# A change to a kernel

A Trainium2 kernel in raw Bass. Each change is traced through the code before it is run; then its result is given, and at the end why.

## The inputs

The reference program's inputs, by name, type and shape:

~~~text
x: float32 [128, 64, 128]
ctx_1024: float32 [128, 64, 128]
mask_BxSxS2_bf1: bool [128, 64, 64]
g_xattn: float32 [4]
g_ffn: float32 [4]
L0_xattn_Wq: float32 [128, 1024]
L0_xattn_Wk: float32 [128, 1024]
L0_xattn_Wv: float32 [128, 1024]
L0_xattn_Wo: float32 [1024, 128]
L0_ffn_W_sw: float32 [128, 8]
L0_ffn_b_sw: float32 [8]
L0_ffn_W1: float32 [8, 128, 512]
L0_ffn_b1: float32 [8, 512]
L0_ffn_W2: float32 [8, 512, 128]
L0_ffn_b2: float32 [8, 128]
L1_xattn_wq: float32 [128, 128]
L1_xattn_bq: float32 [128]
L1_xattn_wk: float32 [128, 128]
L1_xattn_bk: float32 [128]
L1_xattn_wv: float32 [128, 128]
L1_xattn_bv: float32 [128]
L1_xattn_wo: float32 [128, 128]
L1_xattn_bo: float32 [128]
L1_ffn_w1: float32 [512, 128]
L1_ffn_b1: float32 [512]
L1_ffn_w2: float32 [128, 512]
L1_ffn_b2: float32 [128]
L2_xattn_Wq: float32 [128, 128]
L2_xattn_bq: float32 [128]
L2_xattn_Wk: float32 [128, 128]
L2_xattn_bk: float32 [128]
L2_xattn_Wv: float32 [128, 128]
L2_xattn_bv: float32 [128]
L2_xattn_Wo: float32 [128, 128]
L2_xattn_bo: float32 [128]
L2_ffn_router_kernel_DE: float32 [128, 8]
L2_ffn_kernel_gating_EDF: float32 [8, 128, 256]
L2_ffn_kernel_up_EDF: float32 [8, 128, 256]
L2_ffn_kernel_down_EFD: float32 [8, 256, 128]
L3_xattn_Wq: float32 [128, 128]
L3_xattn_bq: float32 [128]
L3_xattn_Wk: float32 [128, 128]
L3_xattn_bk: float32 [128]
L3_xattn_Wv: float32 [128, 128]
L3_xattn_bv: float32 [128]
L3_xattn_Wo: float32 [128, 128]
L3_xattn_bo: float32 [128]
L3_ffn_Wg: float32 [128, 8]
L3_ffn_W1: float32 [8, 128, 512]
L3_ffn_b1: float32 [8, 512]
L3_ffn_W2: float32 [8, 512, 128]
L3_ffn_b2: float32 [8, 128]
~~~

## The kernel

This version passes the check below. Parts that the changes do not touch are left out, as marked.

~~~python
from contextlib import ExitStack
import numpy as np
import concourse.bass as bass
from concourse import mybir
P = 128
ALU = mybir.AluOpType
ACT = mybir.ActivationFunctionType
F32 = mybir.dt.float32
BF16 = mybir.dt.bfloat16
U8 = mybir.dt.uint8
I32 = mybir.dt.int32
U32 = mybir.dt.uint32
AX = mybir.AxisListType
BATCH, SEQ, D = 128, 64, 128
# ... lines 15 to 19 left out
FF = 512
# ... lines 21 to 54 left out
    def par(self, s, buffers=2):
        return (self.t - s) % buffers
# ... lines 57 to 90 left out
    def sb(self, name, shape, dt=F32):
        return self.ctx.enter_context(self.nc.sbuf_tensor(f"{self.name}_{name}", shape, dt))
# ... lines 93 to 101 left out
        ph = Phase(nc, ctx, "setup")
# ... lines 103 to 122 left out
class Head:
    def __init__(self, ph, g, rows, ks, own):
        self.g, self.rows, self.ks, self.own = g, rows, ks, own
        self.got = ph.sb("got", [P, 2, ks, 2, D])
        self.term = ph.sb("term", [P, 2, 2, D])
        self.arrived = [ph.sem(f"arrived{k}") for k in range(2)]
        self.terms_done, self.partly, self.combined = ph.sems("terms_done partly combined")
    def gather(self, nc, pool, t, s, ready, count):
        g = self.g
        for k in range(self.ks):
            for tile in range(2):
                col = t.item(s) * 2 + tile
                pool.wait_ge(ready, count)
                wait(pool, self.terms_done, t.done(s + 2))
                pool.indirect_dma_start(self.got[:, t.par(s), k, tile, :], None, self.rows,
                                        bass.IndirectOffsetOnAxis(ap=g.get[k][:, col:col + 1], axis=0),
                                        bounds_check=self.rows.shape[0] - 1, oob_is_err=False).then_inc(self.arrived[t.par(s)], 16)
    def combine(self, nc, pool, t, s, ready, count):
        g, par, n = self.g, t.par(s), t.done(s)
        tiles = slice(t.item(s) * 2, t.item(s) * 2 + 2)
# ... lines 143 to 147 left out
        for k in range(2):
            last = nc.gpsimd.tensor_tensor(self.term[:, k, :, :], others[k], g.weight[k][:, tiles].unsqueeze(2).broadcast_to([P, 2, D]),
# ... lines 150 to 153 left out
        nc.gpsimd.tensor_tensor(self.term[:, 0, :, :], self.term[:, 0, :, :], self.term[:, 1, :, :], ALU.add).then_inc(self.partly, 1)
        pool.wait_ge(ready, count)
        wait(pool, self.partly, n)
        nc.gpsimd.tensor_tensor(xs, xs, self.term[:, 0, :, :], ALU.add).then_inc(self.combined, 1)
class Router:
# ... lines 159 to 171 left out
        self.chosen, self.before, self.of_batch = ph.sb("chosen", wide, BF16), ph.sb("before", [P, EXPERTS], BF16), ph.sb("of_batch", [P, EXPERTS])
# ... lines 173 to 182 left out
        self.ph, self.steps = ph, {}
# ... lines 184 to 207 left out
        g, par, k = self.g, t.par(s), self.tiles
# ... lines 209 to 235 left out
    def count(self, nc, pe, t, s, bank):
# ... lines 237 to 242 left out
        return nc.tensor.matmul(bank[:, 0:n], ones, self.before[:, :].unsqueeze(1).broadcast_to([P, BATCH_TILES, EXPERTS]),
# ... lines 244 to 262 left out
    def dve(self, nc, dve, t, s, updated, n_updated, read, n_read):
        g, k, V = self.g, self.tiles, nc.vector
# ... lines 265 to 270 left out
        def over(a):
            return a.unsqueeze(1).broadcast_to([P, BATCH_TILES, EXPERTS])
        def over_experts(a):
            return a.unsqueeze(2).broadcast_to([P, BATCH_TILES, EXPERTS])
# ... lines 275 to 337 left out
        if t.live(s + 1):
            dve.wait_ge(self.w_in, self.loads)
            wait(dve, self.rstd_done, n1)
            for tile in range(k):
                last = V.tensor_scalar(
                    g.xn[:, t.item(s + 1) * k + tile, :], g.x[:, t.item(s + 1) * k + tile, :],
                    self.mv[:, t.par(s + 1), tile, 0:1], self.rstd[:, t.par(s + 1), tile:tile + 1], ALU.subtract, ALU.mult)
            last.then_inc(self.xn_done, 1)
    def chain(self, count, name):
        at = [0]
        def link():
            at[0] += 1
            key = (name, at[0])
            if key not in self.steps:
                self.steps[key] = self.ph.sem(f"{name}{at[0]}")
            return self.steps[key], count
        return link
def beats(t, first, n):
    return max(0, min(t - first + 1, n))
def attention_split(nc, g, name, gate_col, wq, bq, wk, bk, wv, bv, wo, bo, kind, mask=None, head=None, router=None):
    ITEMS = TILES // 2
    SCALE = float(1.0 / np.sqrt(np.float32(8)))
    HIDE = float(2.0 ** 100)
    folded, stable = kind == "masked", kind == "stable"
    STAT, NORM, TURN, PROJ = 1, 2, 3, 4
    SCORE, PROB, OUT, STREAM = (5, 6, 7, 8) if stable else (5, 7, 8, 9)
    SLOTS_QK, SLOTS_CTX = 4, 8
    LAST = STREAM + 1
    with ExitStack() as ctx:
        ph = Phase(nc, ctx, name)
        head = head and Head(ph, g, *head)
        tail = router and Router(ph, g, *router, 2)
        wq_s, wk_s, wv_s = ph.sb("wq", [P, D]), ph.sb("wk", [P, D]), ph.sb("wv", [P, D])
        wo_s = ph.sb("wo", [P, 2, D]) if folded else ph.sb("wo", [P, D])
        bq_s, bk_s, bq_scaled = ph.sb("bq", [P, 1]), ph.sb("bk", [P, 1]), ph.sb("bq_scaled", [P, 1])
        bk_masked = ph.sb("bk_masked", [P, 4])
        bv_s, bv_three, bo_s = ph.sb("bv", [P, 1]), ph.sb("bv_three", [P, 3]), ph.sb("bo", [1, D])
        bias, bias_rest = ph.sb("bias", [3, 2, D]), ph.sb("bias_rest", [3, 2, D])
        bias_part, bias_rows = ph.sb("bias_part", [3, 3, 2, D], BF16), ph.sb("bias_rows", [3, 2, D], BF16)
        minus_ones = ph.sb("minus_ones", [P, 64], BF16)
        ctx_t = ph.sb("ctx_t", [P, SLOTS_CTX, 256])
        st, mv = ph.sb("st", [P, 2, 2, 6]), ph.sb("mv", [P, 2, 2, 2])
        var_eps, rstd = ph.sb("var_eps", [P, 2, 2]), ph.sb("rstd", [P, 2, 2])
        xn, xn_t = ph.sb("xn", [P, 2, 2, D]), ph.sb("xn_t", [P, 2, 256])
# ... lines 382 to 388 stand in the diff
            top, rest = ph.sb("top", [P, 4, 8]), ph.sb("top_rest", [P, 4, 8])
            split, top_d = ph.sb("split", [P, 4, 4, 8], BF16), ph.sb("top_d", [P, 2, 8, P], BF16)
        recip, ctx_out = ph.sb("recip", [P, 2, 16]), ph.sb("ctx_out", [P, 2, 2, D])
        ctx_out_t = None if folded else ph.sb("ctx_out_t", [P, 2, 2, 2, 64])
        if mask is not None:
            mask_raw = ph.sb("mask_raw", [P, 2, TILES, 64], U8)
            hide = ph.sb("hide", [P, 2, TILES, 64], BF16)
        X, Z = ph.ps("X", [P, 4, 512]), ph.ps("Z", [P, 4, 512])
        QK = X[:, 0, :] if stable else Z[:, 0, :]
        XV = Z[:, 1, :]
        TOP, RANKS, TURNED = X[:, 0, 0:P], X[:, 3 if stable else 0, 256:384], X[:, 3 if folded else 2, :]
        WO = X[:, 1:3, 0:P] if folded else X[:, 1, 0:256].rearrange("p (t d) -> p t d", t=2)
        (weights_in, cleared, widened, bias_filled, bias_copied, bias_chained, ready, hidden, stats_part, stats_done, eps_done, rstd_done, xn_done, xv_filled, xv_drained, qk_filled, q_ready, qk_drained,
         s_filled, top_done, hi_done, rest_done, mid_done, split_done, top_filled, diag_done, p_filled, relu_done, plus_done, log_done, prob_done,
         o_filled, recip_done, o_drained, turned_filled, turned_drained, wo_filled, wo_drained, ranks_filled, ranks_drained) = ph.sems(
            "weights_in cleared widened bias_filled bias_copied bias_chained ready hidden stats_part stats_done eps_done rstd_done xn_done xv_filled xv_drained qk_filled q_ready qk_drained "
            "s_filled top_done hi_done rest_done mid_done split_done top_filled diag_done p_filled relu_done plus_done log_done prob_done "
            "o_filled recip_done o_drained turned_filled turned_drained wo_filled wo_drained ranks_filled ranks_drained")
        ctx_in = [ph.sem(f"ctx_in{k}") for k in range(SLOTS_CTX)]
        q_masked = [ph.sem(f"q_masked{k}") for k in range(SLOTS_QK)]
        block = ctx.enter_context(nc.Block())
        ident = g.const[:, C_IDENT:C_IDENT + P]
        ones_bf = g.const_bf[0:3, C_ONES:C_ONES + P]
        LOADED = 16 * (8 + 3 * folded)
        T0 = LAST
        DEPTH = LAST + 6 if tail else LAST
        XV_BEATS, TURNED_FROM = ITEMS + PROB - TURN, T0 + 2 if folded else OUT
        TURNED_BEATS = (ITEMS + (T0 + 2 if tail else OUT)) - TURNED_FROM
        RANKS_BEATS = ITEMS + 1
        def turns(t):
            return (not folded and t.live(OUT)) or (tail and t.live(T0 + 2))
        def ranks(t):
            return tail and (t.live(T0 + 3) or tail.batch(t, T0 + 4))
        def reused(t, s, slots):
            return 16 * ((t.t - s) // slots + 1) if t.t >= s else 0
        @block.sync
        def _(sp):
            sp.dma_start(wq_s[:, :], wq).then_inc(weights_in, 16)
            sp.dma_start(wk_s[:, :], wk).then_inc(weights_in, 16)
            sp.dma_start(wv_s[:, :], wv).then_inc(weights_in, 16)
            sp.dma_start(bq_s[:, :], bq).then_inc(weights_in, 16)
            sp.dma_start(bk_s[:, :], bk).then_inc(weights_in, 16)
            if folded:
                sp.dma_start(bias[:, 0, :], bv.partition_broadcast(3)).then_inc(weights_in, 16)
                sp.dma_start(bias[:, 1, :], bo.partition_broadcast(3)).then_inc(weights_in, 16)
# ... lines 434 to 436 left out
                    sp.dma_start(mask_raw[:, h, :, :], mask[h]).then_inc(weights_in, 16)
            else:
                sp.dma_start(bv_s[:, :], bv.unsqueeze(1)).then_inc(weights_in, 16)
                sp.dma_start(bo_s[:, :], bo.unsqueeze(0)).then_inc(weights_in, 16)
                sp.dma_start(wo_s[:, :], wo).then_inc(weights_in, 16)
            if tail:
                tail.load(sp)
            sp.wait_ge(cleared, 1)
            def step(t):
                if t.live(2):
                    wait(sp, xv_filled, beats(t.t - 10 + PROB, TURN, XV_BEATS) if t.t >= 10 else 0)
                    slot = t.par(2, SLOTS_CTX)
                    sp.dma_start(ctx_t[:, slot, :], g.ctx_t[:, t.item(2) * 256:t.item(2) * 256 + 256]).then_inc(ctx_in[slot], 16)
                if t.live(PROJ):
                    slot, before = t.par(PROJ, SLOTS_QK), PROJ + SLOTS_QK
                    wait(sp, qk_drained if stable else q_ready, t.done(PROJ))
                    wait(sp, p_filled, t.done(before))
                    for j in range(4):
                        sp.dma_start(q_m[j:P:4, slot, j, :], q_t[j:P:4, slot, :]).then_inc(q_masked[slot], 16)
            for t in range(2, ITEMS + PROJ):
                step(Step(sp, ITEMS, t))
        @block.gpsimd
        def _(pool):
            nc.gpsimd.memset(q_m[:, :, :, :], 0.0).then_inc(cleared, 1)
            if folded:
                pool.wait_ge(weights_in, LOADED)
                nc.gpsimd.tensor_scalar(hide[:, 1, :, :], mask_raw[:, 1, :, :], HIDE, -HIDE, ALU.mult, ALU.add).then_inc(hidden, 1)
            def step(t):
                if t.live(NORM):
                    pool.wait_ge(ready, 1)
                    wait(pool, stats_done, t.done(NORM))
                    nc.gpsimd.tensor_tensor(var_eps[:, t.par(NORM), :], mv[:, t.par(NORM), :, 1], g.eps[:, 0:2], ALU.add).then_inc(eps_done, 1)
                    pool.wait_ge(ready, 1)
                    wait(pool, eps_done, t.done(NORM))
                    nc.gpsimd.tensor_tensor(rstd[:, t.par(NORM), :], var_eps[:, t.par(NORM), :], g.neg_half[:, 0:2],
                                            ALU.pow).then_inc(rstd_done, 1)
                if head and t.live(1):
                    head.combine(nc, pool, t, 1, ready, 1)
                if head and t.live(0):
                    head.gather(nc, pool, t, 0, ready, 1)
                if tail:
                    tail.pool(nc, pool, t, T0)
            pipeline(pool, ITEMS, T0 + tail.depth() if tail else NORM + 1, step)
            if tail:
                tail.finish(pool, ITEMS)
# ... lines 482 to 488 stand in the diff
            dve.wait_ge(weights_in, LOADED)
            V.tensor_scalar(bq_scaled[:, :], bq_s[:, :], SCALE, None, ALU.mult)
            V.tensor_tensor(bk_masked[:, :], g.const[:, C_JMASK:C_JMASK + 4], bk_s[:, :].broadcast_to([P, 4]), ALU.mult)
            if not folded:
                V.tensor_copy(bv_three[:, :], bv_s[:, :].broadcast_to([P, 3])).then_inc(widened, 1)
                dve.wait_ge(bias_filled, 1)
                V.memset(bias[:, 0, :], 0.0)
                V.tensor_copy(bias[:, 1, :], X[0:3, 1, 0:D]).then_inc(bias_copied, 1)
                dve.wait_ge(bias_copied, 1)
            V.tensor_copy(bias_part[:, 0, :, :], bias[:, :, :]).then_inc(bias_chained, 1)
            dve.wait_ge(bias_chained, 1)
            V.tensor_tensor(bias_rest[:, :, :], bias[:, :, :], bias_part[:, 0, :, :], ALU.subtract).then_inc(bias_chained, 1)
            dve.wait_ge(bias_chained, 2)
            V.tensor_copy(bias_part[:, 1, :, :], bias_rest[:, :, :]).then_inc(bias_chained, 1)
            dve.wait_ge(bias_chained, 3)
            V.tensor_tensor(bias_part[:, 2, :, :], bias_rest[:, :, :], bias_part[:, 1, :, :], ALU.subtract).then_inc(bias_chained, 1)
            dve.wait_ge(bias_chained, 4)
            V.tensor_scalar(bias[:, :, :], bias_part[:, 0, :, :], g.const[0:3, C_IDENT:C_IDENT + 1], None, ALU.mult).then_inc(bias_chained, 1)
            dve.wait_ge(bias_chained, 5)
            V.scalar_tensor_tensor(bias_rest[:, :, :], bias_part[:, 1, :, :], g.const[0:3, C_IDENT + 1:C_IDENT + 2], bias[:, :, :],
                                   ALU.mult, ALU.add).then_inc(bias_chained, 1)
            dve.wait_ge(bias_chained, 6)
            V.scalar_tensor_tensor(bias_rows[:, :, :], bias_part[:, 2, :, :], g.const[0:3, C_IDENT + 2:C_IDENT + 3], bias_rest[:, :, :],
                                   ALU.mult, ALU.add).then_inc(ready, 1)
            if folded:
                V.tensor_scalar(hide[:, 0, :, :], mask_raw[:, 0, :, :], HIDE, -HIDE, ALU.mult, ALU.add).then_inc(hidden, 1)
            if tail:
                tail.prepare(nc, dve)
            def normalise(t):
                dve.wait_ge(ready, 1)
                wait(dve, rstd_done, t.done(NORM))
                wait(dve, xv_filled, beats(t.t - 1, TURN, XV_BEATS))
                for tile in range(2):
                    last = V.tensor_scalar(xn[:, t.par(NORM), tile, :], g.x[:, t.item(NORM) * 2 + tile, :],
                                           mv[:, t.par(NORM), tile, 0:1], rstd[:, t.par(NORM), tile:tile + 1], ALU.subtract, ALU.mult)
                last.then_inc(xn_done, 1)
            def step(t):
                n = t.done(SCORE)
                if t.live(SCORE) and not stable:
                    dve.wait_ge(ready, 1)
                    wait(dve, s_filled, n)
                    V.tensor_reduce(top[:, :, :].rearrange("p r a -> p (r a)"), X[:, :, :].rearrange("p r (a k) -> p (r a) k", k=64),
                                    AX.X, ALU.max).then_inc(top_done, 1)
                    dve.wait_ge(ready, 1)
                    wait(dve, top_done, n)
                    wait(dve, top_filled, t.done(SCORE + 1))
                    V.tensor_copy(split[:, :, 0, :], top[:, :, :]).then_inc(hi_done, 1)
                    dve.wait_ge(ready, 1)
                    wait(dve, hi_done, n)
                    V.tensor_tensor(rest[:, :, :], top[:, :, :], split[:, :, 0, :], ALU.subtract).then_inc(rest_done, 1)
                    dve.wait_ge(ready, 1)
                    wait(dve, rest_done, n)
                    V.tensor_copy(split[:, :, 1, :], rest[:, :, :]).then_inc(mid_done, 1)
                    dve.wait_ge(ready, 1)
                    wait(dve, mid_done, n)
                    V.tensor_tensor(split[:, :, 2, :], rest[:, :, :], split[:, :, 1, :], ALU.subtract).then_inc(split_done, 1)
                if t.live(PROB) and stable:
                    for r in range(4):
                        dve.wait_ge(ready, 1)
                        wait(dve, relu_done, 4 * t.done(PROB) - 3 + r)
# ... lines 549 to 555 stand in the diff
                    dve.wait_ge(ready, 1)
                    wait(dve, recip_done, t.done(OUT))
                    if folded:
# ... lines 559 to 568 stand in the diff
                    wait(dve, p_filled, t.done(SCORE + 2))
                    V.tensor_tensor(top_d[:, t.par(SCORE), :, :], TOP.unsqueeze(1).broadcast_to([P, 8, P]),
                                    g.const[:, C_AMASK:C_AMASK + 8].unsqueeze(2).broadcast_to([P, 8, P]), ALU.mult).then_inc(diag_done, 1)
                if t.live(STREAM):
                    dve.wait_ge(ready, 1)
                    wait(dve, wo_filled, t.done(STREAM))
                    xs = g.x[:, t.item(STREAM) * 2:t.item(STREAM) * 2 + 2, :]
                    V.scalar_tensor_tensor(xs, WO, g.gate[:, gate_col:gate_col + 1], xs,
                                           ALU.mult, ALU.add).then_inc(wo_drained, 1)
                if t.live(NORM):
                    normalise(t)
                if t.live(STAT):
                    if head:
                        dve.wait_ge(ready, 1)
                        wait(dve, head.combined, t.done(STAT))
                    for tile in range(2):
                        last = V.bn_stats(st[:, t.par(STAT), tile, :], g.x[:, t.item(STAT) * 2 + tile, :])
                    last.then_inc(stats_part, 1)
                    dve.wait_ge(ready, 1)
                    wait(dve, stats_part, t.done(STAT))
                    for tile in range(2):
                        last = V.bn_aggr(mv[:, t.par(STAT), tile, :], st[:, t.par(STAT), tile, :])
                    last.then_inc(stats_done, 1)
                if tail:
                    if ranks(t):
                        dve.wait_ge(ready, 1)
                        wait(dve, ranks_filled, beats(t.t, T0 + 3, RANKS_BEATS))
                        if tail.batch(t, T0 + 4):
                            last = tail.read_counts(nc, RANKS[:, 64:128])
                        if t.live(T0 + 3):
                            last = tail.read_scores(nc, t, T0, RANKS[:, 0:16])
                        last.then_inc(ranks_drained, 1)
                    tail.dve(nc, dve, t, T0, wo_drained, t.done(T0), ranks_drained, beats(t.t, T0 + 3, RANKS_BEATS))
            for t in range(ITEMS + DEPTH - 1):
                step(Step(dve, ITEMS, t))
            if tail:
                tail.totals(nc, dve, ITEMS)
        @block.scalar
        def _(act):
            if stable:
                nc.scalar.preload_act_table_set("natural_log_exp_and_others")
            def step(t):
                n = t.done(PROB)
                if t.live(PROB):
                    for r in range(4):
                        act.wait_ge(ready, 1)
                        wait(act, p_filled, n)
                        wait(act, o_filled, t.done(PROB + 2))
                        if stable:
                            nc.scalar.activation(soft[:, t.par(PROB), r, :], Z[:, r, :], ACT.Relu, scale=-1.0).then_inc(relu_done, 1)
                        else:
                            nc.scalar.activation(prob_t[:, t.par(PROB), r, :], Z[:, r, :], ACT.Exp).then_inc(prob_done, 1)
                if t.live(PROJ):
                    act.wait_ge(ready, 1)
                    wait(act, qk_filled, t.done(PROJ))
                    wait(act, p_filled, t.done(PROJ + SLOTS_QK))
                    nc.scalar.activation(k_t[:, t.par(PROJ, SLOTS_QK), :], QK[:, 256:512], ACT.Identity, bias=bk_s[:, :])
                    last = nc.scalar.activation(q_t[:, t.par(PROJ, SLOTS_QK), :], QK[:, 0:256], ACT.Identity, bias=bq_scaled[:, :], scale=SCALE)
                    if not stable:
                        last.then_inc(q_ready, 1)
                        for j in range(4):
                            last = nc.scalar.activation(k_m[:, t.par(PROJ, SLOTS_QK), j, :], QK[:, 256:512], ACT.Identity,
                                                        bias=bk_masked[:, j:j + 1], scale=g.const[:, C_JMASK + j:C_JMASK + j + 1])
                    last.then_inc(qk_drained, 1)
                if t.live(PROB) and stable:
                    sf = soft[:, t.par(PROB), :, :].rearrange("p r n -> p (r n)")
                    act.wait_ge(ready, 1)
                    wait(act, relu_done, 4 * n)
                    nc.scalar.activation(sf, sf, ACT.Ln, bias=g.const[:, C_ONES:C_ONES + 1]).then_inc(log_done, 1)
                if t.live(TURN) or t.live(PROB):
                    act.wait_ge(ready, 1)
                    wait(act, xv_filled, beats(t.t, TURN, XV_BEATS))
# ... lines 641 to 647 stand in the diff
                    wait(act, log_done, n)
                    nc.scalar.activation(sf, sf, ACT.Exp, scale=-1.0).then_inc(prob_done, 1)
                if turns(t):
                    act.wait_ge(ready, 1)
                    wait(act, turned_filled, beats(t.t, TURNED_FROM, TURNED_BEATS))
                    if not folded and t.live(OUT):
                        last = nc.scalar.copy(ctx_out_t[:, t.par(OUT), :, :, :].rearrange("p t b q -> p b t q"),
                                              TURNED[:, 0:256].rearrange("p (b t q) -> p b t q", b=2, t=2))
                    if tail and t.live(T0 + 2):
                        last = nc.scalar.copy(tail.xn_t[:, t.par(T0 + 2), :, :], TURNED[:, 256:512].rearrange("p (k n) -> p k n", n=P))
                    last.then_inc(turned_drained, 1)
            for t in range(ITEMS + DEPTH - 1):
                step(Step(act, ITEMS, t))
        @block.tensor
        def _(pe):
            if not folded:
                pe.wait_ge(weights_in, LOADED)
                pe.wait_ge(widened, 1)
                nc.tensor.matmul(X[0:3, 1, 0:D], bv_three[:, :], wo_s[:, :], start=True, stop=False)
                nc.tensor.matmul(X[0:3, 1, 0:D], g.const[0:1, C_ONES:C_ONES + 3], bo_s[:, :], start=False, stop=True).then_inc(bias_filled, 1)
            def scores_read(t):
                if not stable:
                    wait(pe, top_done, t.done(SCORE))
            def bank_read(t, r):
                if stable:
                    wait(pe, plus_done, 4 * t.done(PROB) - 3 + r)
                else:
                    wait(pe, prob_done, 4 * t.done(PROB) - 3 + r)
            def step(t):
                if t.live(PROB):
                    slot = t.par(PROB, SLOTS_QK)
                    pe.wait_ge(ready, 1)
                    wait(pe, q_masked[slot], 4 * reused(t, PROB, SLOTS_QK))
                    if stable:
                        wait(pe, plus_done, 4 * t.done(PROB + 1))
                    else:
                        wait(pe, diag_done, t.done(PROB))
                        wait(pe, qk_drained, t.done(PROJ + 1))
                    wait(pe, xv_drained, beats(t.t - 1, TURN, XV_BEATS))
                    wait(pe, o_drained, t.done(OUT + 1))
                    if not stable:
                        for tile in range(2):
                            for b in range(2):
                                for r in range(4):
                                    rows = slice(32 * r, 32 * r + 32)
                                    nc.tensor.matmul(Z[64 * b:64 * b + 64, r, 256 * tile:256 * tile + 256], minus_ones[rows, :],
                                                     top_d[rows, t.par(PROB), 4 * tile:4 * tile + 4, 64 * b:64 * b + 64],
                                                     start=tile == 0, stop=False)
                    for tile in range(2):
                        for b in range(2):
                            for r in range(4):
                                rows = slice(32 * r, 32 * r + 32)
                                seq = slice(128 * tile + 64 * b, 128 * tile + 64 * b + 64)
                                last = nc.tensor.matmul(Z[64 * b:64 * b + 64, r, 256 * tile:256 * tile + 256], k_t[rows, slot, seq],
                                                        q_m[rows, slot, :, seq], start=stable and tile == 0, stop=tile == 1 and not folded)
                    if folded:
                        pe.wait_ge(hidden, 2)
                        for tile in range(2):
                            for r in range(4):
                                last = nc.tensor.matmul(Z[:, r, 256 * tile:256 * tile + 256], g.const_bf[:, C_IDENT:C_IDENT + P],
                                                        hide[:, 1, 2 * t.item(PROB) + tile, :].unsqueeze(1).broadcast_to([P, 4, 64]),
                                                        start=False, stop=tile == 1)
                    last.then_inc(p_filled, 1)
                if t.live(SCORE) and not stable:
# ... lines 712 to 719 left out
                    if folded:
                        pe.wait_ge(hidden, 2)
                        for tile in range(2):
                            for r in range(4):
                                nc.tensor.matmul(X[:, r, 256 * tile:256 * tile + 256], g.const_bf[:, C_IDENT:C_IDENT + P],
                                                 hide[:, 0, 2 * t.item(SCORE) + tile, :].unsqueeze(1).broadcast_to([P, 4, 64]),
                                                 start=tile == 0, stop=False)
                    for tile in range(2):
                        for b in range(2):
                            for r in range(4):
                                rows = slice(32 * r, 32 * r + 32)
                                seq = slice(128 * tile + 64 * b, 128 * tile + 64 * b + 64)
                                last = nc.tensor.matmul(X[64 * b:64 * b + 64, r, 256 * tile:256 * tile + 256], q_t[rows, slot, seq],
                                                        k_m[rows, slot, :, seq], start=not folded and tile == 0, stop=tile == 1)
                    last.then_inc(s_filled, 1)
                if t.live(PROJ):
                    pe.wait_ge(ready, 1)
                    wait(pe, ctx_in[t.par(PROJ, SLOTS_CTX)], reused(t, PROJ, SLOTS_CTX))
                    wait(pe, xv_drained, beats(t.t - 1, TURN, XV_BEATS))
                    wait(pe, qk_drained, t.done(PROJ + 1))
                    if not stable:
                        bank_read(t, 0)
                    nc.tensor.matmul(QK[:, 256:512], wk_s[:, :], ctx_t[:, t.par(PROJ, SLOTS_CTX), :], start=True, stop=True)
                    nc.tensor.matmul(QK[:, 0:256], wq_s[:, :], xn_t[:, t.par(PROJ), :], start=True, stop=True).then_inc(qk_filled, 1)
                if stable:
                    stream_out(t)
                if t.live(TURN) or t.live(PROB):
                    pe.wait_ge(ready, 1)
                    bank_read(t, 1)
                    wait(pe, xv_drained, beats(t.t - 1, TURN, XV_BEATS))
                    if t.live(TURN):
                        wait(pe, xn_done, t.done(TURN))
                        for tile in range(2):
                            last = nc.tensor.transpose(XV[:, P * tile:P * tile + P], xn[:, t.par(TURN), tile, :], ident)
                    if t.live(PROB):
                        if folded:
                            nc.tensor.matmul(XV[:, 256:512], ones_bf, bias_rows[:, 0, :].unsqueeze(1).broadcast_to([3, 2, D]),
                                             start=True, stop=False)
                        for tile in range(2):
                            last = nc.tensor.matmul(XV[:, 256 + P * tile:256 + P * tile + P], ctx_t[:, t.par(PROB, SLOTS_CTX), P * tile:P * tile + P],
                                                    wv_s[:, :], start=not folded, stop=not folded or tile == 1)
                    last.then_inc(xv_filled, 1)
                if t.live(OUT):
                    pe.wait_ge(ready, 1)
                    wait(pe, prob_done, t.done(OUT) if stable else 4 * t.done(OUT))
                    if stable:
# ... lines 766 to 783 stand in the diff
                if ranks(t):
                    pe.wait_ge(ready, 1)
                    scores_read(t)
                    wait(pe, turned_drained, beats(t.t - 1, TURNED_FROM, TURNED_BEATS))
                    wait(pe, ranks_drained, beats(t.t - 1, T0 + 3, RANKS_BEATS))
                    if not stable:
                        wait(pe, diag_done, t.done(SCORE + 1))
                    if t.live(T0 + 3):
                        last = tail.score(nc, pe, t, T0, RANKS[:, 0:16])
                    if tail.batch(t, T0 + 4):
                        wait(pe, tail.chosen_done, t.batches(T0 + 4, tail.nb))
                        last = tail.count(nc, pe, t, T0, RANKS[:, 64:128])
                    last.then_inc(ranks_filled, 1)
                if t.live(SCORE) and not stable:
                    pe.wait_ge(ready, 1)
                    wait(pe, split_done, t.done(SCORE))
                    if tail:
                        wait(pe, ranks_drained, beats(t.t - 1, T0 + 3, RANKS_BEATS))
                    nc.tensor.matmul(TOP, split[:, :, :, :].rearrange("p r s a -> p (r s a)"), g.const_bf[:, C_IDENT:C_IDENT + P],
                                     start=True, stop=True).then_inc(top_filled, 1)
                if turns(t):
                    pe.wait_ge(ready, 1)
                    scores_read(t)
                    wait(pe, turned_drained, beats(t.t - 1, TURNED_FROM, TURNED_BEATS))
                    if not folded and t.live(OUT):
                        wait(pe, o_drained, t.done(OUT))
                        for b in range(2):
                            last = nc.tensor.transpose(TURNED[:, P * b:P * b + P], ctx_out[:, t.par(OUT), b, :], ident)
                    if tail and t.live(T0 + 2):
                        last = tail.transpose(nc, pe, t, T0, TURNED[:, 256:512])
                    last.then_inc(turned_filled, 1)
            def stream_out(t):
                if t.live(STREAM):
                    pe.wait_ge(ready, 1)
                    scores_read(t)
                    wait(pe, wo_drained, t.done(STREAM + 1))
                    if not folded:
                        wait(pe, turned_drained, beats(t.t - 1, TURNED_FROM, TURNED_BEATS))
                    wait(pe, o_drained, t.done(STREAM))
                    if folded:
                        for tile in range(2):
                            nc.tensor.matmul(WO[:, tile, :], ones_bf, bias_rows[:, 1, :], start=True, stop=False)
                        for c in range(2):
                            for b in range(2):
                                for tile in range(2):
                                    rows = slice(64 * tile, 64 * tile + 64)
                                    last = nc.tensor.matmul(WO[64 * b:64 * b + 64, tile, :], ctx_out[rows, t.par(STREAM), b, c:P:2],
                                                            wo_s[rows, c, :], start=False, stop=c == 1)
                    else:
                        nc.tensor.matmul(WO, ones_bf, bias_rows[:, 1, :].unsqueeze(1).broadcast_to([3, 2, D]), start=True, stop=False)
# ... lines 834 to 839 left out
def attention_wide(nc, g, t_in, router):
    ITEMS, DEPTH = TILES, 8
    SCALE = 1.0 / 8.0
    with ExitStack() as ctx:
        ph = Phase(nc, ctx, "l0")
# ... lines 845 to 852 left out
        val = ph.sb("val", [P, 2, 2, 8, 64])
        prob = ph.sb("prob", [P, 4, 8, 2, 64])
        top, total, recip = ph.sb("top", [P, 2, 8]), ph.sb("total", [P, 8, 2]), ph.sb("recip", [P, 2, 8, 2])
# ... lines 856 to 904 left out
        def _(pool):
            def step(t):
                n0, n5 = t.done(0), t.done(5)
                if t.live(5):
                    pool.wait_ge(ready, 1)
                    wait(pool, recip_done, n5)
                    nc.gpsimd.tensor_tensor(prob[:, t.par(5, 4), :, :, :], prob[:, t.par(5, 4), :, :, :],
                                            recip[:, t.par(5), :, :].unsqueeze(3).broadcast_to([P, 8, 2, 64]), ALU.mult).then_inc(scaled, 1)
# ... lines 913 to 925 left out
        def _(dve):
# ... lines 927 to 930 left out
            def step(t):
# ... lines 932 to 937 left out
                if t.live(5):
# ... lines 939 to 944 left out
                    nc.vector.reciprocal(recip[:, t.par(5), :, :], total[:, :, :]).then_inc(recip_done, 1)
                if t.live(4):
# ... lines 947 to 952 left out
                    nc.vector.tensor_tensor(prob[:, t.par(4, 4), :, :, :].rearrange("p h a k -> p a h k"), S[:, :, :, :],
                                            top[:, :, :].unsqueeze(3).broadcast_to([P, 2, 8, 64]), ALU.subtract).then_inc(s_drained, 1)
                if t.live(6):
                    dve.wait_ge(ready, 1)
                    wait(dve, o_filled, n6)
                    for b in range(2):
                        rows = slice(64 * (1 - b), 64 * (1 - b) + 64)
                        last = nc.vector.tensor_copy(out_t[rows, t.par(6), :, b, :], O[rows, 1, :, :])
                    last.then_inc(o1_drained, 1)
                if t.live(2) or t.live(7) or t.live(10) or t.live(11) or tail.batch(t, 12):
# ... lines 963 to 972 left out
                    if t.live(7):
                        xs = g.x[:, bass.ds(t.item(7), 1), :]
                        last = nc.vector.scalar_tensor_tensor(xs, MISC[:, P:2 * P].unsqueeze(1), g.gate[:, 0:1], xs, ALU.mult, ALU.add)
# ... lines 976 to 978 left out
                if t.live(1):
# ... lines 980 to 982 left out
                    nc.vector.tensor_scalar(xn[:, t.par(1), :].unsqueeze(1), g.x[:, bass.ds(t.item(1), 1), :],
# ... lines 984 to 992 left out
        def _(act):
            def step(t):
# ... lines 995 to 1007 left out
                if t.live(5):
                    copy_out("v0", n5, val[:, t.par(5), 0, :, :])
                    copy_out("v1", n5, val[:, t.par(5), 1, :, :])
                if t.live(6):
                    act.wait_ge(ready, 1)
                    wait(act, o_filled, n6)
                    for b in range(2):
                        rows = slice(64 * b, 64 * b + 64)
                        last = nc.scalar.copy(out_t[rows, t.par(6), :, b, :], O[rows, 0, :, :])
# ... lines 1017 to 1024 left out
        def _(pe):
            def step(t):
                n3, n4, n5, n6, n7 = (t.done(s) for s in range(3, 8))
                ranks_next = tail.batch(t, 12)
                if t.live(3):
                    for c, (name, w) in enumerate((("k0", wk_s), ("k1", wk_s), ("q0", wq_s), ("q1", wq_s))):
# ... lines 1031 to 1072 left out
                if t.live(4):
# ... lines 1074 to 1077 left out
                    for k in range(8):
                        for b in range(2):
                            for h in range(2):
                                rows = slice(64 * h, 64 * h + 64)
# ... lines 1082 to 1084 left out
                if t.live(6):
# ... lines 1086 to 1091 left out
                    for k in range(8):
                        for b in range(2):
                            for h in range(2):
                                rows, side = slice(64 * h, 64 * h + 64), 64 * (h ^ b)
                                last = nc.tensor.matmul(O[side:side + 64, h, k, :], val[rows, t.par(6), b, k, :],
# ... lines 1097 to 1121 left out
def weigh(nc, g, name, kind, gate_col):
    T, E = TILES, EXPERTS
    ks = 2 if kind == "top2" else 1
    with ExitStack() as ctx:
        ph = Phase(nc, ctx, name)
# ... lines 1127 to 1140 left out
        V = nc.vector
# ... lines 1142 to 1151 left out
        def _(dve):
# ... lines 1153 to 1163 left out
            V.tensor_tensor(soft[:, :, :], g.logits[:, :, :], topv[:, :].unsqueeze(2).broadcast_to([P, T, E]),
                            ALU.subtract).then_inc(shifted, 1)
            if ks == 2:
# ... lines 1167 to 1171 left out
                then(V.tensor_tensor(blocks[:, :, :], total[:, :].unsqueeze(2).broadcast_to([P, E, 16]),
                                     g.const[:, C_BLK:C_BLK + 16].unsqueeze(1).broadcast_to([P, E, 16]), ALU.is_gt))
# ... lines 1174 to 1180 left out
                then(V.tensor_tensor(item_cmp[:, :, :], items.unsqueeze(2).broadcast_to([P, TOP2_TILES, E]),
                                     start[:, :].unsqueeze(1).broadcast_to([P, TOP2_TILES, E]), ALU.is_ge))
                then(V.tensor_reduce(expert[:, :], item_cmp[:, :, :], AX.X, ALU.add))
                then(V.tensor_tensor(item_cmp[:, :, :], item_cmp[:, :, :], nblk[:, :].unsqueeze(1).broadcast_to([P, TOP2_TILES, E]),
# ... lines 1185 to 1199 left out
                for k in range(ks):
                    then(V.tensor_tensor(cand[:, :, :], g.put_row[k][:, :].unsqueeze(2).broadcast_to([P, T, E]),
                                         start_row[:, :].unsqueeze(1).broadcast_to([P, T, E]), ALU.is_ge))
                    then(V.tensor_tensor(cand[:, :, :], cand[:, :, :], shift_step[:, :].unsqueeze(1).broadcast_to([P, T, E]), ALU.mult))
# ... lines 1204 to 1208 left out
                then(V.tensor_tensor(cand[:, :, :], g.logits[:, :, :], topv[:, :].unsqueeze(2).broadcast_to([P, T, E]), ALU.is_equal))
# ... lines 1210 to 1247 left out
def combine_and_store(nc, g, rows, out):
    GROUP = 4
    GROUPS = TILES // GROUP
    with ExitStack() as ctx:
        ph = Phase(nc, ctx, "combine")
        got, term = ph.sb("got", [P, 4, GROUP, D]), ph.sb("term", [P, 2, GROUP, D])
# ... lines 1254 to 1257 left out
        def tiles(n):
            return slice(n * GROUP, n * GROUP + GROUP)
# ... lines 1260 to 1269 left out
        def _(dve):
            for n in range(GROUPS):
# ... lines 1272 to 1274 left out
                nc.vector.tensor_tensor(term[:, n % 2, :, :], got[:, n % 4, :, :],
                                        g.weight[0][:, tiles(n)].unsqueeze(2).broadcast_to([P, GROUP, D]), ALU.mult).then_inc(term_done, 1)
                dve.wait_ge(term_done, n + 1)
                nc.vector.tensor_tensor(g.x[:, tiles(n), :], g.x[:, tiles(n), :], term[:, n % 2, :, :], ALU.add).then_inc(added, 1)
# ... lines 1279 to 1284 left out
def experts(nc, g, name, slots, rows, w1, b1, w2, b2, kind):
# ... lines 1286 to 1290 left out
    with ExitStack() as ctx:
        ph = Phase(nc, ctx, name)
# ... lines 1293 to 1299 left out
        X, Y, H = ph.ps("X", [P, 512]), ph.ps("Y", [P, 512]), ph.ps("H", [P, 4, 512])
# ... lines 1301 to 1354 left out
        def _(dve):
            nc.vector.memset(act_gate[:, :, :], 0.0).then_inc(go, 1)
            def step(t):
# ... lines 1358 to 1369 left out
                if t.live(3):
# ... lines 1371 to 1376 left out
                    else:
                        wait(dve, w2_in[t.par(3)], out_bias_landed)
                        nc.vector.scalar_tensor_tensor(yv, Y[:, :].rearrange("p (s d) -> p s d", s=SUB), 1.0 / C,
                                                       b2_s[:, t.par(3), :].unsqueeze(1).broadcast_to([P, SUB, D]),
# ... lines 1381 to 1440 left out
def bitlinear_ffn(nc, g, t_in):
    ITEMS, DEPTH, UNROLL = TILES // 2, 11, 4
    gate_col = 5
    with ExitStack() as ctx:
        ph = Phase(nc, ctx, "bit")
# ... lines 1446 to 1456 left out
        mult, deq = ph.sb("mult", [P, 2, 4, 2]), ph.sb("deq", [P, 2, 4, 2])
# ... lines 1458 to 1461 left out
        pre, term = ph.sb("pre", [P, 2, 2, FF]), ph.sb("term", [P, 2, D])
# ... lines 1463 to 1471 left out
        V = nc.vector
# ... lines 1473 to 1525 left out
        def _(dve):
# ... lines 1527 to 1549 left out
            def step(t):
                n0, n1, n3, n4, n5, n7, n8, n10, n11 = (t.done(s) for s in (0, 1, 3, 4, 5, 7, 8, 10, 11))
                if t.live(1):
                    dve.wait_ge(ready, 1)
                    wait(dve, rstd_done, n1)
                    for k in range(2):
                        last = V.tensor_scalar(xn[:, t.par(1, 4), k, :].unsqueeze(1), g.x[:, bass.ds(t.item(1) * 2 + k, 1), :],
# ... lines 1557 to 1587 left out
                if t.live(10):
# ... lines 1589 to 1591 left out
                    for k in range(2):
                        last = V.scalar_tensor_tensor(term[:, k, :], Y[:, P * k:P * k + P], deq[:, 1, t.par(10, 4), k:k + 1],
# ... lines 1594 to 1598 left out
                    V.tensor_tensor(xs, xs, term[:, :, :], ALU.add).then_inc(y_added, 1)
# ... lines 1600 to 1614 left out
        def _(act):
            def step(t):
# ... lines 1617 to 1637 left out
                if t.live(9):
                    act.wait_ge(ready, 1)
                    wait(act, ht_filled, n9)
                    nc.scalar.copy(hq_t[:, t.par(9), :, :], HT[:, :, :]).then_inc(ht_drained, 1)
# ... lines 1642 to 1697 left out
def build(nc, t, out):
    with ExitStack() as ctx:
# ... lines 1700 to 1709 left out
        def sb(name, shape, dt=F32):
            return ctx.enter_context(nc.sbuf_tensor(name, shape, dt))
# ... lines 1712 to 1718 left out
        def moe(n, slots, kind, act_kind, col):
            rows = nc.dram_tensor(f"rows{n}", [PAD_ROWS if kind == "top2" else TOKENS, D], F32).ap()
            weigh(nc, g, f"weigh{n}", kind, col)
# ... lines 1722 to 1736 left out
def lay_out(a):
# ... lines 1738 to 1744 left out
    for n, p, tr in (("L1", "L1_xattn_w", True), ("L2", "L2_xattn_W", False), ("L3", "L3_xattn_W", True)):
        for m in "qkvo":
            w = a[p + m]
            w = w.T if tr else w
            rows = slice(None)
# ... lines 1750 to 1782 left out
~~~

## The check

Each version is built for the chip and then run in the instruction-level simulator with its race detector on. The run must end, and the outputs must be finite and agree with the reference within bounds. A version can fail by a data race, a semaphore race, a deadlock, NaN or inf, wrong values, a read of memory that it has not written, or a refusal by the build. The simulator fills memory that was never written with NaN and refuses most reads of bytes that still belong to an earlier tile.

## Change 1, to the kernel above

~~~diff
--- before.py
+++ after.py
@@ -382,7 +382,7 @@
         q_t, k_t = ph.sb("q_t", [P, SLOTS_QK, 256]), ph.sb("k_t", [P, SLOTS_QK, 256])
         q_m = ph.sb("q_m", [P, SLOTS_QK, 4, 256])
         k_m = None if stable else ph.sb("k_m", [P, SLOTS_QK, 4, 256])
-        val = ph.sb("val", [P, 2, 2, 16, 9])
+        val = ph.sb("val", [P, 2, 2, 16, 2, 9])
         prob_t = ph.sb("prob_t", [P, 2, 4, 512])
         soft = ph.sb("soft", [P, 2, 4, 512]) if stable else None
         if not stable:
@@ -482,7 +482,9 @@
         @block.vector
         def _(dve):
             V = nc.vector
-            V.memset(val[:, :, :, :, :], 1.0)
+            for b in range(2):
+                V.memset(val[64 * b:64 * b + 64, :, :, :, 1 - b, :], 0.0)
+                V.memset(val[64 * b:64 * b + 64, :, :, :, b, 8], 1.0)
             if not stable:
                 V.memset(split[:, :, :, :], 0.0)
                 V.memset(minus_ones[:, :], -1.0)
@@ -549,7 +551,7 @@
                         wait(dve, o_filled, t.done(PROB + 2))
                         V.tensor_scalar(prob_t[:, t.par(PROB), r, :], Z[:, r, :], 0.0, None, ALU.max).then_inc(plus_done, 1)
                 if t.live(OUT):
-                    o = Z[:, 2:4, 0:144].rearrange("p b (h c) -> p b h c", c=9)
+                    o = Z[:, 2, 0:288].rearrange("p (h b c) -> p b h c", b=2, c=9)
                     dve.wait_ge(ready, 1)
                     wait(dve, o_filled, t.done(OUT))
                     V.reciprocal(recip[:, :, :], o[:, :, :, 8]).then_inc(recip_done, 1)
@@ -559,10 +561,8 @@
                         wait(dve, wo_filled, t.done(OUT + 2))
                     else:
                         wait(dve, turned_filled, beats(t.t - 2, TURNED_FROM, TURNED_BEATS))
-                    for b in range(2):
-                        last = V.tensor_tensor(ctx_out[:, t.par(OUT), b, :].rearrange("p (h c) -> p h c", c=8), o[:, b, :, 0:8],
-                                               recip[:, b, :].unsqueeze(2).broadcast_to([P, 16, 8]), ALU.mult)
-                    last.then_inc(o_drained, 1)
+                    V.tensor_tensor(ctx_out[:, t.par(OUT), :, :].rearrange("p b (h c) -> p b h c", c=8), o[:, :, :, 0:8],
+                                    recip[:, :, :].unsqueeze(3).broadcast_to([P, 2, 16, 8]), ALU.mult).then_inc(o_drained, 1)
                 if t.live(SCORE) and not stable:
                     dve.wait_ge(ready, 1)
                     wait(dve, top_filled, n)
@@ -641,7 +641,10 @@
                     if t.live(TURN):
                         last = nc.scalar.copy(xn_t[:, t.par(TURN), :], XV[:, 0:256])
                     if t.live(PROB):
-                        last = nc.scalar.copy(val[:, t.par(PROB), :, :, 0:8], XV[:, 256:512].rearrange("p (t h c) -> p t h c", t=2, c=8))
+                        for b in range(2):
+                            rows = slice(64 * b, 64 * b + 64)
+                            last = nc.scalar.copy(val[rows, t.par(PROB), :, :, b, 0:8],
+                                                  XV[rows, 256:512].rearrange("p (t h c) -> p t h c", t=2, c=8))
                     last.then_inc(xv_drained, 1)
                 if t.live(PROB) and stable:
                     act.wait_ge(ready, 1)
@@ -766,18 +769,15 @@
                         wait(pe, plus_done, 4 * t.done(OUT))
                     wait(pe, xv_drained, beats(t.t - 1, TURN, XV_BEATS))
                     bank_read(t, 2)
-                    bank_read(t, 3)
                     wait(pe, o_drained, t.done(OUT + 1))
                     terms = (prob_t, soft) if stable else (prob_t,)
                     for h in range(16):
                         for tile in range(2):
-                            for b in range(2):
-                                rows, side = slice(64 * b, 64 * b + 64), 64 * tile
-                                for k, term in enumerate(terms):
-                                    col = 256 * tile + 64 * (h % 4)
-                                    last = nc.tensor.matmul(Z[side:side + 64, 2 + b, 9 * h:9 * h + 9], term[rows, t.par(OUT), h // 4, col:col + 64],
-                                                            val[rows, t.par(OUT), tile, h, :],
-                                                            start=k == 0, stop=k == len(terms) - 1)
+                            col = 256 * tile + 64 * (h % 4)
+                            for k, term in enumerate(terms):
+                                last = nc.tensor.matmul(Z[64 * tile:64 * tile + 64, 2, 18 * h:18 * h + 18], term[:, t.par(OUT), h // 4, col:col + 64],
+                                                        val[:, t.par(OUT), tile, h, :, :].rearrange("p b c -> p (b c)"),
+                                                        start=k == 0, stop=k == len(terms) - 1)
                     last.then_inc(o_filled, 1)
                 if not stable:
                     stream_out(t)
~~~

### Trace

1. Hunks in order.
- `val` grows from `[P,2,2,16,9]` to `[P,2,2,16,2,9]`.
- The DVE set-up replaces one full memset of `val` with four half-partition memsets.
- The `o` view moves from banks 2 and 3 of Z (144 columns each) to bank 2 (288 columns).
- The two `tensor_tensor` calls that wrote `ctx_out` become one, with `o_drained` on it.
- The ACT copy of XV into `val` splits by `b`, with `xv_drained` on the last.
- PE OUT drops `bank_read(t, 3)` and the `b` loop; K goes from 64 to 128 rows, N from 9 to 18, all into bank 2.

2. Is every byte of `val` written before PE reads it? On rows 0-63 (b=0), block 1 gets zeros in all nine columns and block 0 column 8 gets 1.0. On rows 64-127, block 0 gets zeros and block 1 column 8 gets 1.0. What remains is columns 0:8 of block `b` on rows of `b`, over both tiles and all 16 heads. ACT writes exactly those with `val[rows, t.par(PROB), :, :, b, 0:8]`. Nothing is left unwritten.

3. Are the memsets ordered against the others? They lead the DVE queue, ahead of `bias_rows ... .then_inc(ready, 1)`. ACT and PE each pass `wait_ge(ready, 1)` before touching `val`. The Trainium skill states that the VectorE and ScalarE queues are strict FIFO, and DVE itself passes waits on `bias_chained` before it raises `ready`. ACT's bytes are also disjoint from the memsets' bytes.

4. Memset operands: par (step 576), tile (288), head (18) and column (1) make four free dims. The Trainium skill describes an operand as a start address with step/count pairs in a 4-D layout, the partition count being separate, so four fit. The first three also collapse into one step of 18. Start partitions are 0 and 64.

5. ACT copy, both halves. Source `XV[rows, 256:512]` is [64,2,16,8] and the destination has the same shape; partitions match. When TURN and PROB are both live there are three ACT instructions, and `last` is the b=1 copy. ACT is FIFO, so one `xv_drained` per beat still covers all three, and the count per beat is unchanged.

6. Reuse of `val` slots: with PROB=7, OUT=8, beat 9 writes item 2 into slot 0. Slot 0 was last read by OUT of item 0 at beat 8. ACT waits `o_filled` for `t.done(PROB + 2)`, which at beat 9 is 1, so that read has ended. For the stable kind (6, 7) the same holds at beat 8. The reader side waits `xv_drained` through beat t-1, the beat in which the item's values were copied.

7. The matmul. lhsT is `term[:, t.par(OUT), h // 4, col:col + 64]`, [128,64]; rhs is 18 contiguous columns on 128 rows; output is [64,18] at `Z[64 * tile:..., 2, 18 * h:18 * h + 18]`. The last head ends at 18*15+18 = 288, under 512. Row `64b+k` of `prob_t` holds batch element `b`, as its score matmul writes `Z[64 * b:64 * b + 64, r, ...]`. Column block `b` of the product therefore sums only rows of `b`; the other rows multiply zeros. Column 8 gives the sum of probabilities for that `b`. Old values are reproduced provided probabilities are finite, since 0 times inf would be NaN; the old row sums and outputs used those same entries, and they passed as finite.

8. Accumulation bits. Does one head's `start` damage another? The Trainium skill states that the clear covers the bank in the written quadrants, bits only. Tile 0 writes quadrants 0-1, tile 1 quadrants 2-3. For stable, the k=0 and k=1 matmuls of a group are consecutive, so no other `start` comes between them. Finished heads keep their data.

9. Two column tiles in one bank: K is 128 for both, so there are no different row tiles meeting in bank 2. The skill allows different column tiles into one bank at once. Output starts 0 and 64 are legal column positions.

10. Removed `bank_read(t, 3)`. OUT no longer writes bank 3, but did later PE writes lean on it? The next write is PROB at beat t+1. In the non-stable kinds it waits `xv_drained` through beat t. In ACT's step the four Exp reads come before the XV copies, so FIFO puts the bank 3 read before that increment. Does this last to the end? `XV_BEATS = ITEMS+PROB-TURN` from TURN ends at beat ITEMS+PROB-1, the last PROB beat, so yes. At t=8, the second PROB beat, no OUT had yet run, so this wait already carried the ordering there.

11. Stable kind, same question: PROB waits `plus_done, 4 * t.done(PROB + 1)`, meaning all four DVE reads of the previous beat, each behind its `relu_done`. Bank 3 is free by then.

12. Bank 2: PE writes after `bank_read(t, 2)`; at t=8 non-stable that is 4*2-3+2 = 7, item 1's third Exp. In stable, `plus_done` 4n-1 likewise follows the relu of bank 2. DVE reads after `o_filled`; the next PROB waits `o_drained` for `t.done(OUT + 1)`. ACT may still read bank 3 while PE writes bank 2: different banks.

13. DVE reads. "p (h b c) -> p b h c" gives steps 9, 18, 1 and shape [P,2,16,9]; column 8 gives [P,2,16], matching `recip`. The combined multiply has [P,2,16,8] on all three operands, one from PSUM and one from SBUF. Are three non-collapsible free dims legal for `tensor_tensor`? The passing `prob[...]rearrange("p h a k -> p a h k")` subtraction has three such dims with a PSUM input, and the instruction's layout is three 3-D patterns. It fits.

14. Hazards there: the `recip_done` wait still stands between reciprocal and multiply, and the `ctx_out` slot waits (`wo_filled` or `turned_filled`) are kept. `o_drained` remains one per beat. `last` is assigned anew in the later branches that use it.

15. Space: `val` grows by 2304 bytes per partition. The total cannot be formed from the printed lines.

16. Weighing: no fault was met. The riskiest new access is PE's reuse of bank 3 without the dropped wait, closed by `wait(pe, xv_drained, beats(t.t - 1, TURN, XV_BEATS))` for the non-stable kinds and by `plus_done` for the stable one. The remaining doubt is the unseen space total. The forecast is a pass.

Verdict before the run: it passes the check (chance of passing: 90 in 100).

### Result

The version passed the check. It also gave the right result on a Trainium2 chip.

## Why change 1 passed

A near version failed with a data race:

~~~text
RaceCondition: Single-core race (core 0)
WRITE(l1_val) without proper synchronization with prior op WRITE(l1_val) which is DVE instruction #1301, but this WRITE is only synchronized with DVE instructions through #1300.
Prior Instruction I-19226 : DVE Memset out=[dt.float32@l1_val_set:[[1152, 128], [1, 1152]]] mode=Const constant=0 
Current Instruction I-19227 : DVE Memset out=[dt.float32@l1_val_set+8:[[1152, 64], [18, 64]]] mode=Const constant=1065353216 
~~~

From that version to this one:

~~~diff
--- before.py
+++ after.py
@@ -483,6 +483,6 @@
         def _(dve):
             V = nc.vector
-            V.memset(val[:, :, :, :, :, :], 0.0)
             for b in range(2):
+                V.memset(val[64 * b:64 * b + 64, :, :, :, 1 - b, :], 0.0)
                 V.memset(val[64 * b:64 * b + 64, :, :, :, b, 8], 1.0)
             if not stable:
@@ -562,8 +562,6 @@
                     else:
                         wait(dve, turned_filled, beats(t.t - 2, TURNED_FROM, TURNED_BEATS))
-                    for b in range(2):
-                        last = V.tensor_tensor(ctx_out[:, t.par(OUT), b, :].rearrange("p (h c) -> p h c", c=8), o[:, b, :, 0:8],
-                                               recip[:, b, :].unsqueeze(2).broadcast_to([P, 16, 8]), ALU.mult)
-                    last.then_inc(o_drained, 1)
+                    V.tensor_tensor(ctx_out[:, t.par(OUT), :, :].rearrange("p b (h c) -> p b h c", c=8), o[:, :, :, 0:8],
+                                    recip[:, :, :].unsqueeze(3).broadcast_to([P, 2, 16, 8]), ALU.mult).then_inc(o_drained, 1)
                 if t.live(SCORE) and not stable:
                     dve.wait_ge(ready, 1)
~~~

The place that could break most easily is the set-up of `val`, where several VectorE memsets run with no wait between them. They are safe because no two touch the same bytes. `V.memset(val[64 * b:64 * b + 64, :, :, :, 1 - b, :], 0.0)` clears only the other half's block. `V.memset(val[64 * b:64 * b + 64, :, :, :, b, 8], 1.0)` sets only column 8 of the half's own block.

The near version first cleared everything with `V.memset(val[:, :, :, :, :, :], 0.0)`. Its message shows that write as 128 partitions of 1152 elements, then the ones as 64 partitions with 64 elements at step 18, offset 8. Every element of the second lies inside the first. The second was ordered only through #1300, and the first was #1301.

The deciding rule comes from the message: VectorE's program order does not order two overlapping writes. The Trainium skill measures same-engine read-after-write on VectorE as unsafe without a semaphore, but does not speak of this write pair. The near version on a chip: not run.

Before the change, the printed lines had one `V.memset(val[:, :, :, :, :], 1.0)`, with no second memset of `val` to overlap. The later ACT copies fill columns `0:8` only after `wait_ge(ready, 1)`.

The trace in hindsight. Step 2 holds the deciding fact: its list of rows, blocks and columns shows four memsets on separate bytes. It was used there only to prove that every byte is written. Step 3 asked whether the memsets are "ordered against the others" but answered for ACT and PE, and never compared one memset with the next, which is what the near version failed on. The recounts hold: 576, 288 and 18 in step 4, and 2304 bytes in step 15.

Steps 6, 11 and 12 use `t.done`, whose body is left out. The pass settles step 15's space doubt. It also settles whether the build takes the combined multiply of step 13.

To carry over. When one buffer's fill is split into several VectorE memsets with no wait between them, compare their footprints pairwise; the checker counts an overlap as a race even on one engine.
